# A change to a kernel

A Trainium2 kernel in raw Bass. Each change is traced through the code before it is run; then its result is given, and at the end why.

## The inputs

From the reference program:

~~~python
kernel_name = 'mk_audio_tower_d1_tok_audfeat512_r4_3da636'
_drawn_inputs = setup_inputs
def setup_inputs(seed: int=0):
    np.random.seed(seed)
    _w = jnp.asarray
    def _rec_inputs():
        import jax
        import jax.numpy as jnp
        _rk = jax.random.key(seed)
        x = -0.000392918 + 0.999932 * jax.random.normal(jax.random.fold_in(_rk, 1), (64, 125, 128), jnp.float32)
        return x
    x = _rec_inputs()
    def _L0_tok_setup():
        import jax, jax.numpy as jnp
        import numpy as np
        from jax import lax
        B, T, D = (32, 256, 128)
        UNITS, WINDOW = (128, 3)
        key = jax.random.key(seed)
        k1, k2 = jax.random.split(key)
        x = jax.random.normal(k1, (B, T, D), dtype=jnp.float32)
        kernel = jax.random.normal(k2, (WINDOW, D, UNITS * 3), dtype=jnp.float32) * 0.05
        return {'x': x, 'kernel': kernel}
    _L0_tok_all = _L0_tok_setup()
    _L0_tok_in = {k: v for k, v in _L0_tok_all.items() if k in ('kernel',)}
    del _L0_tok_all
    def _L0_attn_setup():
        import jax, jax.numpy as jnp
        import numpy as np
        BATCH, SEQ, CH, ORDER = (4, 2048, 128, 64)
        def _rtf_kernel(A, B, L):
            C = A.shape[0]
            a = jnp.concatenate([jnp.ones((C, 1), A.dtype), A], axis=-1)
            a_f = jnp.fft.rfft(a, n=L, axis=-1)
            b_f = jnp.fft.rfft(B, n=L, axis=-1)
            return jnp.fft.irfft(b_f / a_f, n=L, axis=-1)
        key = jax.random.key(seed)
        k1, k2, k3 = jax.random.split(key, 3)
        x = jax.random.normal(k1, (BATCH, SEQ, CH), dtype=jnp.float32)
        A = 0.01 * jax.random.normal(k2, (CH, ORDER), dtype=jnp.float32)
        B = 0.01 * jax.random.normal(k3, (CH, ORDER), dtype=jnp.float32)
        h0 = jnp.zeros((1,), dtype=jnp.float32)
        return {'x': x, 'A': A, 'B': B, 'h0': h0}
    _L0_attn_all = _L0_attn_setup()
    _L0_attn_in = {k: v for k, v in _L0_attn_all.items() if k in ('A', 'B', 'h0')}
    del _L0_attn_all
    def _L0_ffn_setup():
        import jax, jax.numpy as jnp
        import numpy as np
        TOP_K = 2
        key = jax.random.key(seed)
        k1, k2, k3, k4 = jax.random.split(key, 4)
        B, S, D, F, E = (4, 128, 128, 512, 16)
        hidden_states = jax.random.normal(k1, (B, S, D), dtype=jnp.float32)
        gate_weight = jax.random.normal(k2, (E, D), dtype=jnp.float32) * 0.02
        w1 = jax.random.normal(k3, (E, F, D), dtype=jnp.float32) * 0.02
        w2 = jax.random.normal(k4, (E, D, F), dtype=jnp.float32) * 0.02
        return {'hidden_states': hidden_states, 'gate_weight': gate_weight, 'w1': w1, 'w2': w2}
    _L0_ffn_all = _L0_ffn_setup()
    _L0_ffn_in = {k: v for k, v in _L0_ffn_all.items() if k in ('gate_weight', 'w1', 'w2')}
    del _L0_ffn_all
    return {'x': x, 'L0_tok_kernel': _L0_tok_in['kernel'], 'L0_attn_A': _L0_attn_in['A'], 'L0_attn_B': _L0_attn_in['B'], 'L0_attn_h0': _L0_attn_in['h0'], 'L0_ffn_gate_weight': _L0_ffn_in['gate_weight'], 'L0_ffn_w1': _L0_ffn_in['w1'], 'L0_ffn_w2': _L0_ffn_in['w2']}
def setup_inputs(seed=0):
    import zlib
    import numpy as np
    out = dict(_drawn_inputs(seed))
    spreads = {}
    factors = {'L0_attn_A': 5.213}
    for name, (base, spread) in spreads.items():
        noise = np.random.default_rng([zlib.crc32(name.encode()), seed]).standard_normal(out[name].shape)
        drawn = base * np.exp(spread * noise) if base else spread * noise
        out[name] = jnp.asarray(drawn.astype(out[name].dtype))
    for name, factor in factors.items():
        out[name] = (out[name] * factor).astype(out[name].dtype)
    return out
~~~

## The kernel

This version passes the check below. Parts that the changes do not touch are left out, as marked.

~~~python
from contextlib import ExitStack
import numpy as np
import concourse.bass as bass
from concourse import mybir
FP32 = mybir.dt.float32
FP32R = mybir.dt.float32r
BF16 = mybir.dt.bfloat16
I32 = mybir.dt.int32
ALU = mybir.AluOpType
ACT = mybir.ActivationFunctionType
AX = mybir.AxisListType
B, TIN, D = 64, 125, 128
WIN = 3
T = TIN - WIN + 1
ORDER = 64
NF = T // 2 + 1
E, FF = 16, 512
EPS = 1e-5
CB = 4
# ... lines 20 to 32 left out
HB = 8
NHB = B // HB
QB = 16
# ... lines 36 to 43 stand in the diff
UNROLL = 24
GG = 3
GSLOTS = 8
GBUF = GG * GSLOTS
QA = 2
REGS = 6
NA = -(-(2 * QA * QB * T - E * (SLOT - 1)) // SLOT) // REGS * REGS
NB = NT - NA
# ... lines 52 to 54 left out
OG = 4
ON_ACT = 16
PER_Q = ON_ACT // OG
# ... lines 58 to 103 left out
def build(nc, x, wconv, fa, fb, h0, gate, w1, w2, dft, idft, route, match, out, kpad, table):
# ... lines 105 to 109 left out
    def sem(name):
        return ctx.enter_context(nc.semaphore(name))
    with ctx:
# ... lines 113 to 117 left out
        H = sb("H", [128, B, D])
        XN = sb("XN", [128, B, D])
# ... lines 120 to 128 left out
        def carve(*dims, dt=FP32):
            n = int(np.prod(dims))
            words = n if dt != BF16 else (n + 1) // 2
            part = arena[:, used[0]:used[0] + words]
            used[0] += words
            assert used[0] <= ARENA, used[0]
            if dt != FP32:
                part = part.bitcast(dt)[:, 0:n]
            if len(dims) == 2:
                part = part.rearrange("p (a b) -> p a b", a=dims[0])
            if len(dims) == 3:
                part = part.rearrange("p (a b c) -> p a b c", a=dims[0], b=dims[1])
# ... lines 141 to 151 left out
        x2T = carve(2, 4, T)
# ... lines 153 to 155 left out
        mm2 = carve(3, B)
        ve2 = carve(B)
        rs2 = carve(B)
# ... lines 159 to 170 left out
        at = used[0]
# ... lines 172 to 195 left out
        at = E * FF
# ... lines 197 to 207 left out
        mx = gl0[:, 0:2 * B].rearrange("p (n b) -> p n b", n=2)
        wgt = gl1[:, 0:3 * B].rearrange("p (n b) -> p n b", n=3)
# ... lines 210 to 217 left out
        ident = sb("ident", [128, 128])
# ... lines 219 to 237 left out
        oneb = sb("oneb", [128, 128], BF16)
# ... lines 239 to 249 left out
        P = [pb(f"P{n}") for n in range(8)]
        PG, PX, PH, PR, PW = P[0:3], P[3], (P[4], P[5]), P[5:7], P[7]
        PK = (P[4], P[7], P[7], P[7])
        PT = P[4]
        PRT = P[5]
        XP = (P[0], P[1], P[2], P[3], P[6], P[7])
# ... lines 256 to 263 stand in the diff
                MATCH_AT[q, a], at_ring = at_ring, at_ring + 1
        for m in range(12, E):
            W1_AT[m], at_ring = at_ring, at_ring + 1
# ... lines 267 to 321 left out
        ve2_ready = sem("ve2_ready")
        rstd2 = sem("rstd2")
# ... lines 324 to 329 stand in the diff
        diff_ready = sem("diff_ready")
        wgt_ready = sem("wgt_ready")
        onehot = sem("onehot")
        bits_ready = sem("bits_ready")
        ring_read = sem("ring_read")
        ring_mm = sem("ring_mm")
# ... lines 336 to 342 left out
        eid_mm = sem("eid_mm")
        eid_ready = sem("eid_ready")
# ... lines 345 to 364 left out
        xr = x.rearrange("(n b) t d -> n t b d", b=CB)
        w1r = w1.rearrange("e (q p) d -> p e q d", p=128)
# ... lines 367 to 373 stand in the diff
        def row_of(n):
            return XN[:, n] if n < UNROLLED else rows[(n - UNROLLED) % GBUF]
# ... lines 376 to 378 left out
        def store(queue, n):
            queue.wait_ge(mixed, n + 1)
            for lo, hi in ((0, SPLIT), (SPLIT, T)):
                queue.dma_start(ov[lo:hi, 4 * n:4 * n + 4], H[lo:hi, 4 * n:4 * n + 4]).then_inc(out_done, 16)
        block = ctx.enter_context(nc.Block())
        @block.sync
        def _(sp):
            def load_x(c):
                for lo, hi in ((0, SPLIT), (SPLIT, TIN)):
                    sp.dma_start(xin[lo:hi, c % XBUF], xr[c, lo:hi]).then_inc(x_in[c % XBUF], 16)
            wr = wconv.rearrange("w d n -> d w n")
            def load_wk(g):
                sp.dma_start(wk[:, :, g * D:(g + 1) * D], wr[:, :, g * D:(g + 1) * D]).then_inc(wk_in[g], 16)
# ... lines 392 to 396 left out
            sp.dma_start(ab[:, 0], fa).then_inc(ab_in, 16)
            sp.dma_start(ab[:, 1], fb).then_inc(ab_in, 16)
            sp.dma_start(dft_sb[:], dft).then_inc(ab_in, 16)
            sp.dma_start(idft_sb[:], idft).then_inc(ab_in, 16)
            sp.dma_start(h0c[:], bass.AP(h0.tensor, 0, [[0, 128], [1, 1]])).then_inc(ab_in, 16)
            sp.dma_start(gate_in[:], gate).then_inc(ab_in, 16)
            for n in range(2, XBUF):
                load_x(n)
            sp.dma_start(route_sb[:], route).then_inc(const_in, 16)
            sp.dma_start(match_in[:], match).then_inc(const_in, 16)
            sp.wait_ge(pool_const, 1)
            sp.dma_start(table[0:TROW, :], zero[:, 0:D]).then_inc(zero_out, 16)
            sp.dma_start(bass.AP(table.tensor, (TROW + T) * D, [[TROW * D, B], [1, (TROW - T) * D]]),
                         zero[0:B, 0:(TROW - T) * D]).then_inc(zero_out, 16)
            def load_piece(q):
                if q >= 2:
                    sp.wait_ge(hank_ready, q - 1)
                sp.dma_start(stage[:, q % 2], hankel(q)).then_inc(stage_in[q % 2], 16)
            for c in range(2, NCH):
                if c + 2 < NCH:
                    sp.wait_ge(x_transposed, c + 3 - XBUF)
                    load_x(c + 2)
                if c == HLAG:
                    sp.wait_ge(kpad_out, 16)
# ... lines 421 to 425 left out
            sp.wait_ge(conv_mm, HRES * HP // CG)
            sp.dma_start(w1raw[:, E // 2:E], w1r[:, E // 2:E]).then_inc(w1_in[0], 16)
            sp.wait_ge(conv_mm, NCG)
            sp.dma_start(w1raw[:, 0:E // 2], w1r[:, 0:E // 2]).then_inc(w1_in[1], 16)
            tv = table[TROW:, :].rearrange("(b t) d -> t b d", t=TROW)[0:T]
            def write_table(g):
# ... lines 432 to 437 stand in the diff
            def clear(m, lo, hi):
                sp.wait_ge(ring_mm, W1_AT[m] + 1)
                sp.dma_start(esum[:, lo * FF:hi * FF],
                             bass.AP(table.tensor, 0, [[0, 128], [1, (hi - lo) * FF]])).then_inc(esum_zero, 16)
            for g in range(QA):
                write_table(g)
            sp.wait_ge(zero_out, 32)
# ... lines 445 to 453 stand in the diff
                store(sp, n)
            sp.wait_ge(out_done, 4 * NHB * 16)
        @block.gpsimd
        def _(pool):
            pool.memset(onef[:], 1.0)
            pool.memset(oneb[:], 1.0)
# ... lines 460 to 464 left out
            pool.affine_select(out=ident[:], in_=onef[:], compare_op=ALU.is_equal, fill=0.0, base=0,
# ... lines 466 to 490 left out
            nc.gpsimd.tensor_scalar(cmat[:], ident[:], 1.0 / D, None, ALU.subtract).then_inc(pool_const, 1)
            same8 = same_in.unsqueeze(1).to_broadcast([128, 8, E])
            pool.wait_ge(const_in, 32)
            nc.gpsimd.tensor_scalar(matchb[:], match_in[:], 1.0, None, ALU.mult).then_inc(match_ok, 1)
# ... lines 495 to 504 left out
            nc.gpsimd.tensor_scalar(rankb[:], rank_in, 1.0, None, ALU.mult).then_inc(pool_const, 1)
            def rstd_of(g):
                pool.wait_ge(ve2_ready, g + 1)
                qb = slice(g * QB, (g + 1) * QB)
                nc.gpsimd.tensor_tensor(rs2[0:T, qb], ve2[0:T, qb], mhalf[0:T], ALU.pow).then_inc(rstd2, 1)
# ... lines 510 to 533 left out
            pool.wait_ge(table_out[0], 2 * QA * 16)
            pool.wait_ge(zero_out, 32)
            for g, (first, count) in enumerate(GROUPS):
                if g >= EARLY_GROUPS:
                    pool.wait_ge(group_mm, g - (GSLOTS if g >= EARLY_GROUPS + GSLOTS else EARLY_GROUPS) + 1)
                for n in range(first, first + count):
                    if n == QA * QB:
                        pool.wait_ge(table_out[1], 2 * (NQ - QA) * 16)
# ... lines 542 to 549 left out
            for i, e in enumerate(in_parts):
# ... lines 551 to 553 left out
                nc.gpsimd.tensor_tensor(suml[:, i % 2], esum[:, e * FF:(e + 1) * FF], sumh[:, i % 2].bitcast(FP32),
                                        ALU.subtract).then_inc(sum_low, 1)
        @block.tensor
        def _(pe):
            def x_transposes(c, k, nth):
                pe.wait_ge(x_in[k], 32 * (nth + 1))
# ... lines 560 to 564 left out
            def gate_products(g, k, wpart, xpart, place):
                for w in range(WIN):
                    mm = nc.tensor.matmul(PG[g][:, 0:NV], wpart[:, w, g * D:(g + 1) * D], xpart[:, k, w:w + NV],
                                          start=(place == 0 and w == 0), stop=(place == 2 and w == WIN - 1))
                return mm
            def gates(c, k):
                pe.wait_ge(xl_ready, c + 1)
                for g in range(3):
# ... lines 573 to 575 left out
                    for place, (wpart, xpart) in enumerate(((wh, xh), (wh, xl), (wl, xh))):
                        mm = gate_products(g, k, wpart, xpart, place)
                    mm.then_inc(gate_mm, 1)
# ... lines 579 to 584 stand in the diff
                    pe.wait_ge(H_ready, c - 1)
                for q in range(CB):
                    mm = nc.tensor.transpose(PH[k][0:T, q * D:(q + 1) * D], hT[:, k, q * T:(q + 1) * T], ident[:])
                mm.then_inc(h_transposed, 1)
            def w1_transposes(m):
                e = (m + E // 2) % E
                pe.wait_ge(w1_in[m // (E // 2)], 16)
                pe.wait_ge(ring_read, W1_AT[m] - 1)
                for q in range(4):
# ... lines 594 to 610 stand in the diff
            def counts_behind(q, lo, hi):
                if lo == 0:
                    pe.wait_ge(count_ready, q)
# ... lines 614 to 616 left out
                for c in range(lo, hi):
                    nc.tensor.matmul(PK[q][0:T, :], spread(c, T), samef[:].unsqueeze(1).to_broadcast([128, 4, 128]),
                                     start=(c == 0), stop=False)
# ... lines 620 to 625 stand in the diff
                                          start=True, stop=True)
                mm.then_inc(count_mm, 1)
                nc.tensor.matmul(bank[0:T, :], trib[0:T, 0:T], mask[0:T, q].unsqueeze(1).to_broadcast([T, 2, QW]),
                                 start=(q == 0), stop=False)
                pe.wait_ge(count_ready, q + 1)
                for h in range(2):
                    nc.tensor.matmul(both[:, :, h * 128:(h + 1) * 128], spread(2 * q + h, T),
                                     befb[:].unsqueeze(1).to_broadcast([128, 2, 128]), start=False, stop=False)
                nc.tensor.matmul(both[:, :, 128:256], spread(2 * q, T),
                                 samef[:].unsqueeze(1).to_broadcast([128, 2, 128]), start=False, stop=False)
                nc.tensor.matmul(bank[0:T, :], identb[0:T, 0:T], OH[0:T, q].rearrange("p k b e -> p (k b e)"),
                                 start=False, stop=True).then_inc(rank_mm, 1)
                base = P[q][:, 4:6]
                nc.tensor.matmul(base, oneb[0:1, :], biasb[0:1, :], start=True, stop=False)
                for c in range(2 * q):
                    nc.tensor.matmul(base, samef[:], spread(c, 2), start=False, stop=False)
                nc.tensor.matmul(P[q][:, 5:6], samef[:], cntP[:, 2 * q:2 * q + 1], start=False, stop=False)
                nc.tensor.matmul(base, befb[:], cntP[:, 2 * q:2 * q + 2], start=False, stop=True).then_inc(base_mm, 1)
# ... lines 644 to 649 stand in the diff
                        pe.wait_ge(ring_read, MATCH_AT[q, n // OG] + 1)
                    b, k = n // 2, n % 2
                    mm = nc.tensor.matmul(P[q][:, QW + b * E:QW + (b + 1) * E], ohl[q % 2][0:T, n],
                                          OHc[0:T, q % 2, k * QW + b * E:k * QW + (b + 1) * E], start=(k == 0),
# ... lines 654 to 667 stand in the diff
                                     start=True, stop=True).then_inc(ring_mm, 1)
# ... lines 669 to 674 stand in the diff
                mm.then_inc(VT_mm, 1)
            pe.wait_ge(pool_const, 1)
# ... lines 677 to 746 left out
            def totals(nth, chunks):
                for c in range(chunks):
# ... lines 749 to 754 stand in the diff
                pe.wait_ge(ends_ready, nth)
# ... lines 756 to 761 stand in the diff
                        mm = nc.tensor.matmul(bank[:, 0:HBs.shape[-1]], part[:, c], HBs[:, k, c],
                                              start=(c == 0 and k == 0), stop=(c == chunks - 1 and k == 1))
                mm.then_inc(code_mm, 1)
            def g_transposes(g, landed, sources):
# ... lines 766 to 768 left out
                for j, src in enumerate(sources):
                    mm = nc.tensor.transpose(PT[:, j * SLOT:(j + 1) * SLOT], src, ident[:])
# ... lines 771 to 783 left out
            def load_experts(parity, block):
                pe.load(words[parity], eid[0:1, bass.ds(block, 1)])
            def expert(n, bank, stat, k, signal):
# ... lines 787 to 790 left out
                elif n == 4:
                    pe.wait_ge(ring_read, MATCH_AT[NQ - 1, PER_Q - 1] + 1)
# ... lines 793 to 798 left out
            def expert_of(n):
                if n % REGS == 0 and n + REGS < NT:
                    if n + 2 * REGS > NA:
                        pe.wait_ge(eid_ready, 2)
                    load_experts((n // REGS + 1) % 2, n // REGS + 1)
                g = next(i for i, (first, count) in enumerate(GROUPS) if first <= n < first + count)
                pe.wait_ge(GT_ready, g + 1)
# ... lines 806 to 828 stand in the diff
            pick_transposes(0)
            matches(1)
            picks(1)
            pick_transposes(1)
# ... lines 833 to 850 stand in the diff
            for c in range(NCHUNK):
                nc.tensor.matmul(count_at, spread(c, 128), samef[:, 0:E], start=(c == 0), stop=(c == NCHUNK - 1))
            totals(2, NCHUNK)
            tile_base(2)
            picks(3)
            pick_transposes(3)
            for m in range(12, E):
                w1_transposes(m)
            pe.wait_ge(idx_ready, 1)
            transposes_of(0)
            pe.wait_ge(eid_ready, 1)
            load_experts(0, 0)
            tile_experts(2, NB)
            codes(2, P[7], HBB, NCHUNK, 4 * QA)
            pe.wait_ge(ring_read, W1_AT[E - 1] + 1)
            for n in range(UNROLLED):
                if n % GG == 0:
                    transposes_of(n // GG + 1)
                expert_of(n)
                if n in RT_AT:
                    pe.wait_ge(R_ready, 1)
                    h = RT_AT.index(n)
                    if h == 0:
                        pe.wait_ge(ring_read, MATCH_AT[NQ - 1, PER_Q - 1] + 1)
                    else:
                        pe.wait_ge(RT_low, h)
                    for k in range(4):
                        b = (4 * h + k) * HB
                        mm = nc.tensor.transpose(PRT[:, k * T:(k + 1) * T],
                                                 L[0:T, b:b + HB].rearrange("p b e -> p (b e)"), ident[0:T, 0:T])
                    mm.then_inc(RT_mm, 1)
            with pe.Fori(0, PASSES) as i:
                for j in range(GSLOTS):
# ... lines 884 to 891 left out
                    for k in range(GG):
                        at = j * GG + k
# ... lines 894 to 907 left out
            for e in range(E):
# ... lines 909 to 913 left out
                else:
# ... lines 915 to 917 left out
                    nc.tensor.matmul(P[e % 4][:, :], oner[:], suml[:, k], start=False, stop=True).then_inc(hsum_mm, 1)
# ... lines 919 to 938 left out
        def _(act):
# ... lines 940 to 948 left out
            def copy_xT(c, k, first):
# ... lines 950 to 952 left out
                nc.scalar.copy(xh[:, k], PX[:, 0:XW]).then_inc(xh_ready, 1)
# ... lines 954 to 958 left out
            def copy_w1T(m):
                e = (m + E // 2) % E
                act.wait_ge(ring_mm, W1_AT[m] + 1)
                if m == 0:
                    act.wait_ge(zero_out, 32)
                    act.wait_ge(match_ok, 1)
                nc.scalar.copy(w1T[:, e * FF:(e + 1) * FF], PR[W1_AT[m] % 2][:, :]).then_inc(ring_read, 1)
            def filters(q, k, nth):
                act.wait_ge(stage_in[k], 16 * (nth + 1))
# ... lines 968 to 971 left out
                nc.scalar.copy(dst, stage[:, k, :, ::-1]).then_inc(hank_ready, 1)
# ... lines 973 to 978 left out
            nc.scalar.copy(abT[:].rearrange("p a c -> p (a c)"), PW[0:ORDER, 0:256]).then_inc(filt_ev, 1)
# ... lines 980 to 1015 left out
            nc.scalar.copy(gateT[:, 0:E], PW[:, 0:E]).then_inc(gateT_ready, 1)
            def norm2(b):
                g = b // QB
                act.wait_ge(nmr_ready, g + 1)
                a = nc.scalar.activation(XN[0:T, b], H[0:T, b], ACT.Identity, bias=nmr[0:T, b:b + 1],
                                         scale=rs2[0:T, b:b + 1])
# ... lines 1022 to 1031 stand in the diff
                    act.wait_ge(const_in, 32)
                if q >= 2:
                    act.wait_ge(pick_mm, q - 1)
                nc.scalar.mul(OHc[0:T, q % 2], OH[0:T, q].rearrange("p k b e -> p (k b e)"),
                              code_t[0:T]).then_inc(OHc_ready, 1)
            def copy_V(q):
# ... lines 1038 to 1040 left out
                nc.scalar.copy(Vs[:], P[q][:, QW:2 * QW]).then_inc(V_ready, 1)
            def copy_bits(q):
                act.wait_ge(bits_mm, q + 1)
                if q >= 1:
                    act.wait_ge(ring_mm, MATCH_AT[q - 1, PER_Q - 1] + 1)
                nc.scalar.copy(bitsT[:], PK[q][:, 0:T]).then_inc(bitsT_ready, 1)
            def low_onehots(q):
                if q >= 2:
                    act.wait_ge(pick_mm, q - 1)
                for a in range(PER_Q):
                    act.wait_ge(ring_mm, MATCH_AT[q, a] + 1)
                    nc.scalar.activation(ohl[q % 2][0:T, a * OG:(a + 1) * OG].rearrange("p n s -> p (n s)"),
                                         PR[MATCH_AT[q, a] % 2][0:T, :], ACT.Relu,
                                         bias=below[0:T]).then_inc(ring_read, 1)
            for n in range(7):
                copy_x2T(n)
            for n in range(7, 12):
# ... lines 1058 to 1079 stand in the diff
            def copy_GT(g, bank):
                act.wait_ge(group_mm, g + 1)
                copy_PT(bank, GG)
# ... lines 1083 to 1088 left out
            def silus_past(g):
                copy_of(g + 1)
                for n in range(GROUPS[g - 1][0] + 1 if g else 0, GROUPS[g][0] + 1):
                    silu_of(n)
                    if n in RT_AT:
                        h = RT_AT.index(n)
# ... lines 1095 to 1119 stand in the diff
            nc.scalar.activation(wgt[0:T, 2], wgt[0:T, 0], ACT.Sigmoid, scale=-1.0).then_inc(wgt_ready, 1)
            for g in range(UNROLLED // GG):
                silus_past(g)
# ... lines 1123 to 1128 left out
            def last_copy(nth):
                act.wait_ge(last_transposed, nth)
                copy_PT((TRIPLES + nth) % 2, 1)
# ... lines 1132 to 1141 left out
            for i, e in enumerate(in_parts):
                if i >= 2:
                    act.wait_ge(hsum_mm, in_parts[i - 2] + 1)
                nc.scalar.copy(sumh[:, i % 2], esum[:, e * FF:(e + 1) * FF]).then_inc(sum_high, 1)
            act.wait_ge(y_transposed, 1)
            for b in range(HB):
                nc.scalar.mul(yh[:, b], P[4][:, 0:128], bmask[:, b:b + 1]).then_inc(yh_ready, 1)
# ... lines 1149 to 1151 left out
        def _(dve):
            v = nc.vector
            def moments(st, m, ve, done, count, ready):
# ... lines 1155 to 1160 left out
                v.tensor_scalar(m[:, 2], m[:, 2], 1.0 / D, EPS, ALU.mult, ALU.add).then_inc(done, 1)
                dve.wait_ge(done, count + 2)
                v.tensor_scalar(m[:, 0], m[:, 0], 0.5, None, ALU.mult).then_inc(done, 1)
                v.tensor_tensor(ve, m[:, 1], m[:, 2], ALU.add).then_inc(ready, 1)
            def cell_sums(c, k):
                v.scalar_tensor_tensor(out=cc[:, k], in0=fg[:, k], scalar=-1.0, in1=zg[:, k],
                                       op0=ALU.add, op1=ALU.mult).then_inc(cell_step, 1)
# ... lines 1168 to 1170 left out
                v.tensor_tensor_scan(cc[:, k], fg[:, k], cc[:, k], 0.0, ALU.mult, ALU.subtract).then_inc(cell_step, 1)
            def cell_out(c, k):
# ... lines 1173 to 1175 left out
                v.tensor_tensor(hT[:, k], cc[:, k], og[:, k], ALU.mult).then_inc(h_ready, 1)
# ... lines 1177 to 1180 left out
            def H_of(c, q):
                at = c * CB + q
# ... lines 1183 to 1194 left out
            def norm(c, k):
                dve.wait_ge(rstd1, c + 1)
                for q in range(CB):
                    at = c * CB + q
# ... lines 1199 to 1202 left out
            def low_part(c, k):
                dve.wait_ge(xh_ready, c + 1)
                v.tensor_tensor(xl[:, k], PX[:, 0:XW], xh[:, k].bitcast(FP32), ALU.subtract).then_inc(xl_ready, 1)
            for g in range(3):
# ... lines 1207 to 1212 left out
                v.tensor_tensor(wl[:, :, n], wk[:, :, n], wh[:, :, n].bitcast(FP32), ALU.subtract).then_inc(wsplit, 1)
# ... lines 1214 to 1288 left out
            def bn(b):
                a = v.bn_stats(st2[0:T, b], H[0:T, b])
                if b % QB == QB - 1:
                    a.then_inc(bn2, 1)
            def moments2(g):
                qb = slice(g * QB, (g + 1) * QB)
                st, m = st2[0:T, qb], mm2[0:T, :, qb]
                dve.wait_ge(bn2, 3 * g + 1)
                v.tensor_tensor(m[:, 1], st[:, :, 1], st[:, :, 4], ALU.subtract)
                v.tensor_tensor(m[:, 2], st[:, :, 2], st[:, :, 5], ALU.add)
                v.tensor_tensor(m[:, 0], st[:, :, 1], st[:, :, 4], ALU.add).then_inc(bn2, 1)
                dve.wait_ge(bn2, 3 * g + 2)
                v.scalar_tensor_tensor(out=m[:, 1], in0=m[:, 1], scalar=0.25, in1=m[:, 1], op0=ALU.mult, op1=ALU.mult)
                v.tensor_scalar(m[:, 0], m[:, 0], 0.5, None, ALU.mult)
                v.tensor_scalar(m[:, 2], m[:, 2], 1.0 / D, EPS, ALU.mult, ALU.add).then_inc(bn2, 1)
                dve.wait_ge(bn2, 3 * g + 3)
                v.tensor_tensor(ve2[0:T, qb], m[:, 1], m[:, 2], ALU.add).then_inc(ve2_ready, 1)
            def shift(g):
                dve.wait_ge(rstd2, g + 1)
                qb = slice(g * QB, (g + 1) * QB)
                v.scalar_tensor_tensor(out=nmr[0:T, qb], in0=mm2[0:T, 0, qb], scalar=-1.0, in1=rs2[0:T, qb],
                                       op0=ALU.mult, op1=ALU.mult).then_inc(nmr_ready, 1)
# ... lines 1311 to 1315 left out
            def top2(q, between):
                def then(ins, i):
                    rs[0] += 1
                    ins.then_inc(route_step, 1)
                    between(i)
                    dve.wait_ge(route_step, rs[0])
                def each(part):
                    return part.unsqueeze(2).to_broadcast([T, QB, E])
                rk = rankb[0:T].unsqueeze(1).to_broadcast([T, QB, E])
                qb = slice(q * QB, (q + 1) * QB)
                given = P[q][0:T, 0:QW].rearrange("p (b e) -> p b e", b=QB)
                rest = LW[0:T, q % 2]
                dve.wait_ge(logits_mm, 4 * q + 4)
                for k, src in enumerate((given, rest)):
                    pick, best, first = OH[0:T, q, k], mx[0:T, k, qb], firstb[0:T, k]
                    then(v.tensor_reduce(best, src, AX.X, ALU.max), 6 * k)
                    then(v.tensor_tensor(pick, src, each(best), ALU.is_equal), 6 * k + 1)
                    then(v.tensor_tensor(pick, pick, rk, ALU.mult), 6 * k + 2)
                    then(v.tensor_reduce(first, pick, AX.X, ALU.max), 6 * k + 3)
                    a = v.tensor_tensor(pick, rk, each(first), ALU.is_equal)
                    then(a, 6 * k + 4)
                    if k == 0:
                        then(v.scalar_tensor_tensor(out=rest, in0=pick, scalar=NEG, in1=given, op0=ALU.mult,
                                                    op1=ALU.add), 5)
                both = mask[0:T, q].rearrange("p (b e) -> p b e", b=QB)
                v.tensor_tensor(both, OH[0:T, q, 0], OH[0:T, q, 1], ALU.add).then_inc(mask_ready, 1)
            def counts(q):
                dve.wait_ge(count_mm, q + 1)
                v.tensor_copy(cntP[:, 2 * q:2 * q + 2], P[q][:, 0:2]).then_inc(count_ready, 1)
# ... lines 1345 to 1374 left out
            def placed(q):
                dve.wait_ge(VT_mm, q + 1)
                for h in range(2):
                    c = 2 * q + h
                    src = P[q][:, h * 128:(h + 1) * 128]
                    v.scalar_tensor_tensor(out=VTa[:, c], in0=iotb[:, 0:128], scalar=Rlo[:, c:c + 1], in1=src,
                                           op0=ALU.is_ge, op1=ALU.mult)
                    v.scalar_tensor_tensor(out=VTb[:, c], in0=iotb[:, 0:128], scalar=Rlo[:, c:c + 1], in1=src,
                                           op0=ALU.is_lt, op1=ALU.mult).then_inc(VT_ready, 1)
            def nothing(i):
                pass
            dve.wait_ge(pool_const, 4)
            for b in range(2 * QB):
                bn(b)
                if b == QB - 1:
                    moments2(0)
            moments2(1)
            def more_stats(g):
                def between(i):
                    lo = g * QB + (4 * i + 2) // 3
# ... lines 1395 to 1403 stand in the diff
                step(v.tensor_scalar(tiles_i[:, 1:2], tiles_i[:, 0:1], 7, None, ALU.arith_shift_right))
                if nth == 1:
                    v.tensor_copy(tiles_f[:, 0:1], tiles_i[:, 1:2])
                    v.tensor_copy(tilesb[:, 0:1], tiles_i[:, 1:2]).then_inc(tiles_ready, 1)
                else:
                    step(v.tensor_copy(tiles_f[:, 1:2], tiles_i[:, 1:2]))
                    v.tensor_tensor(tilesb[:, 1:2], tiles_f[:, 1:2], taken[:], ALU.subtract).then_inc(tiles_ready, 1)
            def tile_ends(n):
                v.scalar_tensor_tensor(out=ends[:, 0:n], in0=iotb[0:E - 1, 0:n], scalar=tend[0:E - 1, 0:1],
                                       in1=pow16[0:E - 1, 0:n], op0=ALU.is_ge, op1=ALU.mult).then_inc(ends_ready, 1)
# ... lines 1414 to 1431 left out
            def tile_onehots(HBs, c):
                n = HBs.shape[-1]
                for k in range(2):
                    v.tensor_scalar(HBs[:, k, c], iotb[:, 0:n], RX[:, k, c:c + 1], code_b[:, c:c + 1],
                                    ALU.is_equal, ALU.mult).then_inc(HB_ready, 1)
            def experts_of_tiles(nth, lo, n):
                dve.wait_ge(eid_mm, nth)
                word = slice(lo // REGS, (lo + n) // REGS)
                step(v.tensor_reduce(eidf[0:1, word], eid_at[nth - 1].rearrange("p (n k) -> p n k", k=REGS), AX.X, ALU.add))
                v.tensor_copy(eid[0:1, word], eidf[0:1, word]).then_inc(eid_ready, 1)
            def index_list(nth, bank, lo, n):
                dve.wait_ge(code_mm, nth)
                at = idx[:, lo:lo + n]
                step(v.tensor_scalar(at, bank[:, 0:n].bitcast(I32), 16, None, ALU.arith_shift_right))
                v.tensor_scalar(at, at, float((127 - EXPO - 1) * TROW), own_row, ALU.subtract, ALU.max).then_inc(idx_ready, 1)
            words = [dve.alloc_register(f"dve_experts{k}") for k in range(2)]
            place = dve.alloc_register("dve_place")
            def load_experts(parity, block):
                dve.load(words[parity], eid[0:1, bass.ds(block, 1)])
            def accumulate(n, bank, k):
# ... lines 1452 to 1457 left out
                at = esum[:, bass.ds(first, FF)]
                v.tensor_tensor(at, at, bank[:, :], ALU.add).then_inc(esum_step, 1)
            def add_tile(n):
                if n == 0:
                    dve.wait_ge(esum_zero, 64)
                if n % REGS == 0 and n + REGS < NT:
                    if n + 2 * REGS > NA:
                        dve.wait_ge(eid_ready, 2)
# ... lines 1466 to 1478 left out
            places_in_list(2 * QA, ALU.is_ge)
            low_onehots(1, 0)
            low_onehots(1, 1)
            for c in range(2 * QA):
                tile_onehots(HBA, c)
            placed(0)
            placed(1)
            index_list(1, P[4], 0, NA)
            tile_ends(NA)
            top2(2, more_stats(2))
            for b in range(2 * QB + (4 * 11 + 2) // 3, 3 * QB):
                bn(b)
# ... lines 1491 to 1498 stand in the diff
                if i in (7, 9):
# ... lines 1500 to 1530 stand in the diff
            for n in range(16):
                add_tile(n)
            dve.wait_ge(wgt_ready, 1)
            dve.wait_ge(pick_mm, NQ)
            by_quarter = [a[0:T].rearrange("p (q b) e -> p q b e", q=NQ) for a in (L, Ltmp)]
            for k, dst in enumerate(by_quarter):
                w = wgt[0:T, 1 + k].rearrange("p (q b) -> p q b", q=NQ).unsqueeze(3).to_broadcast([T, NQ, QB, E])
                step(v.tensor_tensor(dst, OH[0:T, :, k], w, ALU.mult))
                add_tile(16 + k)
            v.tensor_tensor(L[0:T], L[0:T], Ltmp[0:T], ALU.add).then_inc(R_ready, 1)
            for n in range(18, UNROLLED):
                add_tile(n)
                if n in RT_AT:
                    h = RT_AT.index(n)
                    dve.wait_ge(RT_high, h + 1)
                    v.tensor_tensor(xl[:, h, 0:4 * T], PRT[:, 0:4 * T], xh[:, h, 0:4 * T].bitcast(FP32),
                                    ALU.subtract).then_inc(RT_low, 1)
# ... lines 1548 to 1555 left out
            for e in range(E):
# ... lines 1557 to 1559 left out
                v.tensor_tensor_reduce(out=junk[e % 2], in0=w2_sb[:, e], in1=P[e % 4][:, :], scale=1.0, scalar=0.0,
                                       op0=ALU.mult, op1=ALU.add, accum_out=y[:, e:e + 1]).then_inc(y_step, 1)
            dve.wait_ge(y_step, E)
            v.tensor_tensor(yrep[:], y.unsqueeze(1).to_broadcast([128, HB, E]),
                            small[:, 1].unsqueeze(1).to_broadcast([128, HB, E]), ALU.mult).then_inc(y_step, 1)
# ... lines 1565 to 1571 left out
            for n in range(2 * NHB):
                dve.wait_ge(mix_mm, n + 1)
                hv = H[0:T, 4 * n:4 * (n + 1)].rearrange("p b c -> p (b c)")
                v.tensor_tensor(hv, P[n % 4][0:T, :], hv, ALU.add).then_inc(mixed, 1)
# ... lines 1576 to 1594 left out
~~~

## The check

Each version is built for the chip and then run in the instruction-level simulator with its race detector on. The run must end, and the outputs must be finite and agree with the reference within bounds. A version can fail by a data race, a semaphore race, a deadlock, NaN or inf, wrong values, a read of memory that it has not written, or a refusal by the build. The simulator fills memory that was never written with NaN and refuses most reads of bytes that still belong to an earlier tile. The race detector takes semaphore waits and drains, with what follows from them, as order. Queue order serves between TensorE's matmuls and transposes, except in the row-tile case below; on another engine it does not order a compute instruction's write after an earlier compute instruction's read, whatever the distance. It also counts as data races, when nothing orders them, two engines on one PSUM bank and 32-partition quadrant, reads included; two matmuls from different row tiles of one tiling mode into one bank and quadrant; and two Pool instructions in which different Q7 cores both read or both write the same 16 partitions, the cores being counted from each operand's start partition. A wait on an engine's compute instruction covers its earlier compute instructions. Most reads of SBUF or PSUM bytes last written under another tensor's name are refused, padding included.

## Change 1, to the kernel above

~~~diff
--- before.py
+++ after.py
@@ -36,8 +36,10 @@
 NQ = B // QB
 QW = QB * E
 NORM_POOL = (8, 8, 0, 0)
-NORM_ACT = [list(range(q * QB, (q + 1) * QB - NORM_POOL[q])) for q in range(NQ)]
+NORM_DVE = (0, 0, 0, 6)
+NORM_ACT = [list(range(q * QB, (q + 1) * QB - NORM_POOL[q] - NORM_DVE[q])) for q in range(NQ)]
 NCHUNK = 2 * NQ
+X2_FIRST = 13
 SLOT = 128
 NTOK = B * T
 NT = (2 * NTOK + E * (SLOT - 1)) // SLOT
@@ -256,8 +258,12 @@
         total_at, base_at, count_at = P[2][:, 400:401], P[2][:, 402:403], P[2][:, 384:384 + E]
         eid_at = (P[0][0:1, 408:408 + NA], P[2][0:1, 408:408 + NB])
         W1_AT, MATCH_AT = {}, {}
-        at_ring = 2 * NHB
-        for part, q in ((range(0, 2), 0), ((), 1), (range(2, 10), 2), (range(10, 12), 3)):
+        X2_AT = list(range(X2_FIRST))
+        at_ring = X2_FIRST
+        for part, q in (((), 0), ((), 1), (range(0, 10), 2), (range(10, 12), 3)):
+            if q == 2:
+                X2_AT += range(at_ring, at_ring + 2 * NHB - X2_FIRST)
+                at_ring += 2 * NHB - X2_FIRST
             for m in part:
                 W1_AT[m], at_ring = at_ring, at_ring + 1
             for a in range(PER_Q):
@@ -324,6 +330,7 @@
         nmr_ready = sem("nmr_ready")
         xn2_act = sem("xn2_act")
         xn2_pool = sem("xn2_pool")
+        xn2_dve = sem("xn2_dve")
         logits_mm = sem("logits_mm")
         route_step = sem("route_step")
         mask_ready = sem("mask_ready")
@@ -367,7 +374,7 @@
         FILT_LAST = 12
         W1_FIRST = 12
         RT_AT = (23, 26)
-        RSTD_AT = (8, 18)
+        RSTD_AT = (7, 19)
         in_parts = list(range(3, E, 2))
         def expert_bank(n):
             return XP[n % len(XP)]
@@ -432,6 +439,8 @@
                 sp.wait_ge(xn2_act, g + 1)
                 if NORM_POOL[g]:
                     sp.wait_ge(xn2_pool, g + 1)
+                if NORM_DVE[g]:
+                    sp.wait_ge(xn2_dve, 1)
                 for lo, hi in ((0, SPLIT), (SPLIT, T)):
                     sp.dma_start(tv[lo:hi, g * QB:(g + 1) * QB],
                                  XN[lo:hi, g * QB:(g + 1) * QB]).then_inc(table_out[g // QA], 16)
@@ -445,9 +454,9 @@
             clear(7, 8, 16)
             write_table(2)
             clear(11, 0, 4)
-            write_table(3)
             clear(13, 4, 6)
             clear(15, 6, 8)
+            write_table(3)
             sp.wait_ge(group_mm, EARLY_GROUPS)
             sp.dma_start(w2_sb, w2.rearrange("e d f -> d e f")).then_inc(w2_in, 16)
             for n in range(0, 2 * NHB, 2):
@@ -579,6 +588,11 @@
             def keep_warm(bank, n):
                 for _ in range(n):
                     nc.tensor.matmul(bank[:, 0:128], onef[:], onef[:], start=True, stop=True)
+            def stay_warm(n, wide=False):
+                place = P[1][:, :] if wide else P[3][:, 256:512]
+                cols = oneb[:].unsqueeze(1).to_broadcast([128, 4 if wide else 2, 128])
+                for _ in range(n):
+                    nc.tensor.matmul(place, oneb[:], cols, start=True, stop=True)
             def h_transposes(c, k, first):
                 pe.wait_ge(h_ready, c + 1)
                 if not first:
@@ -594,17 +608,18 @@
                     mm = nc.tensor.transpose(PR[W1_AT[m] % 2][:, q * 128:(q + 1) * 128], w1raw[:, e, q], ident[:])
                 mm.then_inc(ring_mm, 1)
             def logits(n):
-                pe.wait_ge(ring_read, n + 1)
+                pe.wait_ge(ring_read, X2_AT[n] + 1)
                 bank, at = P[n // 4], (n % 4) * 64
                 for q in range(4):
                     mm = nc.tensor.matmul(bank[0:T, at + q * E:at + q * E + WARM], x2T[:, n % 2, q], gateT[:, 0:WARM],
                                           start=True, stop=True)
                 mm.then_inc(logits_mm, 1)
             def x2_transposes(n):
-                if n >= 2:
-                    pe.wait_ge(ring_read, n - 1)
+                at = X2_AT[n]
+                if at >= 2:
+                    pe.wait_ge(ring_read, at - 1)
                 for q in range(4):
-                    mm = nc.tensor.transpose(PR[n % 2][:, q * T:(q + 1) * T], H[0:T, 4 * n + q], ident[0:T, 0:T])
+                    mm = nc.tensor.transpose(PR[at % 2][:, q * T:(q + 1) * T], H[0:T, 4 * n + q], ident[0:T, 0:T])
                 mm.then_inc(ring_mm, 1)
             def spread(c, n):
                 return cntP[:, c:c + 1].to_broadcast([128, n])
@@ -620,6 +635,7 @@
             def ranks(q):
                 bank = PK[q]
                 both = bank[0:T, :].rearrange("p (k n) -> p k n", k=2)
+                stay_warm((0, 4, 2, 1)[q], q >= 2)
                 pe.wait_ge(mask_ready, q + 1)
                 for h in range(2):
                     mm = nc.tensor.matmul(P[q][:, h:h + 1], mask[0:T, q, h * 128:(h + 1) * 128], oneb[0:T, 0:1],
@@ -644,6 +660,8 @@
             def picks(q):
                 pe.wait_ge(OHc_ready, q + 1)
                 for n in range(2 * QB):
+                    if n == ON_ACT - OG:
+                        stay_warm(3 if q < 2 else 1, q >= 2)
                     if n >= ON_ACT:
                         pe.wait_ge(onehot, q * ((2 * QB - ON_ACT) // OB) + (n - ON_ACT) // OB + 1)
                     else:
@@ -654,14 +672,20 @@
                                           stop=(k == 1))
                 mm.then_inc(pick_mm, 1)
             def bit_transposes(q):
+                stay_warm((5, 6, 8, 4)[q], q >= 2)
                 pe.wait_ge(bits_ready, q + 1)
                 if q >= 1:
                     pe.wait_ge(bitsT_ready, q)
                 nc.tensor.transpose(PK[q][:, 0:T], bits_f[0:T], ident[0:T, 0:T]).then_inc(bits_mm, 1)
             def matches(q):
+                stay_warm((4, 3, 1, 5)[q], q >= 2)
                 pe.wait_ge(bitsT_ready, q + 1)
                 for a in range(PER_Q):
                     at = MATCH_AT[q, a]
+                    if a == 2 and q == 0:
+                        tile_base(1)
+                    if a == 2 and q != 2:
+                        stay_warm(3 if q == 3 else 5, q == 3)
                     pe.wait_ge(ring_read, at - 1)
                     part = slice(a * OG * BITS, (a + 1) * OG * BITS)
                     nc.tensor.matmul(PR[at % 2][0:T, :], bitsT[part, :], matchb[part, :],
@@ -669,6 +693,7 @@
                     if q == 2 and a >= 1:
                         counts_behind(3, 2 * (a - 1), 2 * a)
             def pick_transposes(q):
+                stay_warm(2 if q >= 2 else 4, q >= 2)
                 pe.wait_ge(V_ready, q + 1)
                 for h in range(2):
                     mm = nc.tensor.transpose(P[q][:, h * 128:(h + 1) * 128], Vs[:, h * 128:(h + 1) * 128], ident[:])
@@ -749,6 +774,8 @@
                     mm = nc.tensor.matmul(total_at, samef[:], cntP[:, c:c + 1], start=(c == 0), stop=(c == chunks - 1))
                 mm.then_inc(total_mm, 1)
             def tile_base(nth):
+                if nth == 2:
+                    stay_warm(4, True)
                 pe.wait_ge(tiles_ready, nth)
                 nc.tensor.matmul(base_at, befe[:], tilesb[:, nth - 1:nth], start=True, stop=True).then_inc(tile_base_mm, 1)
             def tile_experts(nth, n):
@@ -756,6 +783,8 @@
                 nc.tensor.matmul(eid_at[nth - 1], onef[0:E - 1, 0:1], ends[:, 0:n], start=True, stop=True).then_inc(eid_mm, 1)
             def codes(nth, bank, HBs, chunks, before):
                 for c in range(chunks):
+                    if c >= chunks - 2:
+                        stay_warm((2 if c == chunks - 2 else 1) * (2 if nth == 1 else 1), nth == 2)
                     pe.wait_ge(VT_ready, c + 1)
                     for k, part in enumerate((VTa, VTb)):
                         pe.wait_ge(HB_ready, before + 2 * c + k + 1)
@@ -806,23 +835,19 @@
                 j = n - GROUPS[g][0]
                 signal = last_mm if n >= NT - REGS else group_mm if j == 0 else None
                 expert(n, expert_bank(n), GTs[:, g % 2, j * SLOT:(j + 1) * SLOT], n, signal)
-            for n in range(2 * NHB):
+            for n in range(X2_FIRST):
                 x2_transposes(n)
                 if n == 10:
                     ranks(0)
-                if n == 13:
+                if n == 12:
                     counts_behind(1, 0, 2)
-                if n == 14:
-                    ranks(1)
-                    totals(1, 2 * QA)
                 if n >= 1:
                     logits(n - 1)
-            logits(2 * NHB - 1)
+            ranks(1)
+            totals(1, 2 * QA)
+            logits(X2_FIRST - 1)
             pe.wait_ge(match_ok, 1)
-            for m in range(0, 2):
-                w1_transposes(m)
             bit_transposes(0)
-            tile_base(1)
             matches(0)
             picks(0)
             bit_transposes(1)
@@ -833,18 +858,23 @@
             codes(1, P[4], HBA, 2 * QA, 0)
             counts_behind(2, 0, 4)
             tile_experts(1, NA)
-            for m in range(2, 8):
+            for n in range(X2_FIRST, 2 * NHB):
+                x2_transposes(n)
+                if n > X2_FIRST:
+                    logits(n - 1)
+            logits(2 * NHB - 1)
+            for m in range(0, 5):
                 w1_transposes(m)
             ranks(2)
-            for m in range(8, 10):
+            for m in range(5, 10):
                 w1_transposes(m)
             bit_transposes(2)
             matches(2)
             picks(2)
+            ranks(3)
             pick_transposes(2)
             for m in range(10, 12):
                 w1_transposes(m)
-            ranks(3)
             bit_transposes(3)
             matches(3)
             pe.wait_ge(VT_ready, 6)
@@ -1022,10 +1052,10 @@
                 if b == NORM_ACT[g][-1]:
                     a.then_inc(xn2_act, 1)
             def copy_x2T(n):
-                act.wait_ge(ring_mm, n + 1)
+                act.wait_ge(ring_mm, X2_AT[n] + 1)
                 if n >= 2:
                     act.wait_ge(logits_mm, n - 1)
-                nc.scalar.copy(x2T[:, n % 2].rearrange("p b t -> p (b t)"), PR[n % 2][:, 0:4 * T]).then_inc(ring_read, 1)
+                nc.scalar.copy(x2T[:, n % 2].rearrange("p b t -> p (b t)"), PR[X2_AT[n] % 2][:, 0:4 * T]).then_inc(ring_read, 1)
             def code_OH(q):
                 act.wait_ge(mask_ready, q + 1)
                 if q == 0:
@@ -1058,22 +1088,22 @@
                 for b in NORM_ACT[0][2 * (n - 7):2 * (n - 6)]:
                     norm2(b)
                 copy_x2T(n)
-            for n in range(12, 16):
-                if n == 14:
-                    code_OH(0)
-                for b in NORM_ACT[1][2 * (n - 12):2 * (n - 11)]:
-                    norm2(b)
-                copy_x2T(n)
+            copy_x2T(12)
+            code_OH(0)
+            for b in NORM_ACT[1][:4]:
+                norm2(b)
             code_OH(1)
-            for m in range(0, 2):
-                copy_w1T(m)
             copy_bits(0)
             low_onehots(0)
             copy_V(0)
+            for b in NORM_ACT[1][4:]:
+                norm2(b)
             copy_bits(1)
             low_onehots(1)
             copy_V(1)
-            for m in range(2, 8):
+            for n in range(X2_FIRST, 2 * NHB):
+                copy_x2T(n)
+            for m in range(0, 5):
                 copy_w1T(m)
             def copy_PT(bank, count):
                 nc.scalar.copy(GTs[:, bank, 0:count * SLOT], PT[:, 0:count * SLOT]).then_inc(GT_ready, 1)
@@ -1095,25 +1125,27 @@
                         act.wait_ge(RT_mm, h + 1)
                         nc.scalar.copy(xh[:, h, 0:4 * T], PRT[:, 0:4 * T]).then_inc(RT_high, 1)
             code_OH(2)
-            for m in range(8, 10):
+            for m in range(5, 10):
                 copy_w1T(m)
             copy_bits(2)
             low_onehots(2)
+            for b in NORM_ACT[2][:2]:
+                norm2(b)
             copy_V(2)
+            code_OH(3)
             for m in range(10, 12):
                 copy_w1T(m)
-            for b in NORM_ACT[2]:
-                norm2(b)
-            code_OH(3)
             copy_bits(3)
             low_onehots(3)
-            for b in NORM_ACT[3][:6]:
+            for b in NORM_ACT[2][2:8]:
                 norm2(b)
             copy_V(3)
-            for b in NORM_ACT[3][6:]:
+            for b in NORM_ACT[2][8:]:
                 norm2(b)
             for m in range(12, E):
                 copy_w1T(m)
+            for b in NORM_ACT[3]:
+                norm2(b)
             copy_of(0)
             act.wait_ge(diff_ready, 2)
             nc.scalar.activation(wgt[0:T, 1], wgt[0:T, 0], ACT.Sigmoid)
@@ -1395,9 +1427,10 @@
                     for b in range(lo, min(g * QB + (4 * i + 6) // 3, (g + 1) * QB)):
                         bn(b)
                 return between
-            top2(0, nothing)
-            shift(0)
-            shift(1)
+            def shifts(i):
+                if i in (2, 8):
+                    shift(i // 8)
+            top2(0, shifts)
             def tile_counts(nth):
                 dve.wait_ge(total_mm, nth)
                 step(v.tensor_scalar(tiles_i[:, 0:1], total_at, float((nth - 1) * (SLOT - 1)), None, ALU.add))
@@ -1491,8 +1524,6 @@
             counts(2)
             moments2(2)
             experts_of_tiles(1, 0, NA)
-            dve.wait_ge(eid_ready, 1)
-            load_experts(0, 0)
             def between(i):
                 if i == 5:
                     places(2)
@@ -1500,31 +1531,36 @@
                     low_onehots(2, (i - 7) // 2)
                 if i == 10:
                     shift(2)
-                if i not in (5, 7, 9):
-                    for b in range(3 * QB + 2 * i, min(3 * QB + 2 * i + 2, 4 * QB)):
-                        bn(b)
             top2(3, between)
             counts(3)
-            for b in [58, 59, 62, 63]:
+            v.tensor_tensor(wgt[0:T, 0], mx[0:T, 0], mx[0:T, 1], ALU.subtract).then_inc(diff_ready, 1)
+            for b in range(3 * QB, 3 * QB + 6):
                 bn(b)
-            moments2(3)
-            v.tensor_tensor(wgt[0:T, 0], mx[0:T, 0], mx[0:T, 1], ALU.subtract).then_inc(diff_ready, 1)
             places(3)
             placed(2)
             low_onehots(3, 0)
+            for b in range(3 * QB + 6, 4 * QB):
+                bn(b)
+            moments2(3)
             dve.wait_ge(total_mm, 2)
             step(v.tensor_scalar(small[:, 0], count_at, 1.0, None, ALU.max))
             tile_counts(2)
             low_onehots(3, 1)
-            shift(3)
             second_list()
             places_in_list(NCHUNK, ALU.is_lt)
             dve.wait_ge(code_mm, 1)
             for c in range(NCHUNK):
                 tile_onehots(HBB, c)
+            shift(3)
+            placed(3)
             experts_of_tiles(2, NA, NB)
-            placed(3)
+            for b in range(4 * QB - NORM_DVE[3], 4 * QB):
+                a = v.tensor_scalar(XN[0:T, b], H[0:T, b], mm2[0:T, 0, b:b + 1], rs2[0:T, b:b + 1],
+                                    ALU.subtract, ALU.mult)
+            a.then_inc(xn2_dve, 1)
             index_list(2, P[7], NA, NB)
+            dve.wait_ge(eid_ready, 1)
+            load_experts(0, 0)
             dve.wait_ge(diff_ready, 1)
             v.tensor_tensor(wgt[0:T, 0], wgt[0:T, 0], rs2[0:T], ALU.mult).then_inc(diff_ready, 1)
             step(v.reciprocal(small[:, 1], small[:, 0]))
~~~

### Trace

1. Hunks in order.
- NORM_DVE moves b=58..63 from ScalarE to VectorE, so NORM_ACT[3] is 48..57. X2_FIRST=13.
- X2_AT and W1_AT renumber the PR ring (P[5], P[6]).
- New semaphore `xn2_dve`; RSTD_AT goes from (8, 18) to (7, 19).
- write_table(3) gains a wait and moves after clears 13 and 15.
- `stay_warm` writes P[3][:,256:512] or all of P[1]. It is added in ranks, picks, bit_transposes, matches, pick_transposes, tile_base(2) and codes.
- logits, x2_transposes and copy_x2T use X2_AT. tile_base(1) moves into matches(0).
- The PE order delays x2 13..15 and advances ranks(3). The ScalarE order follows, with norm2 calls spread out.
- VectorE: shifts go inside top2(0); bn, moments2(3), shift(3), placed(3) and load_experts move; a new norm writes XN.

2. Ring numbers. x2 0..12 take 0..12, MATCH q0 13..16, q1 17..20, x2 13..15 take 21..23, and w1 0..9 take 24..33. MATCH q2 takes 34..37, w1 10,11 take 38,39, MATCH q3 40..43, w1 12..15 44..47. PE issues x2 0..12, matches(0), matches(1), x2 13..15, w1 0..4, w1 5..9, matches(2), w1 10..11, matches(3), w1 12..15. ScalarE copies in the same order. Both counters therefore match the numbering.

3. Slot reuse in the ring. x2_transposes(13) has at=21 and waits `ring_read` 20, so index 19, the last user of bank 1, has been read. First trips: at=2 waits 1. Last: w1(15) at 47 waits 46. logits(13) waits X2_AT+1=22. copy_x2T(13) waits `logits_mm` 12, so logits(11) has finished with x2T slot 1.

4. Does the narrow `stay_warm` damage logits in P[3]? logits(12..15) start at columns 0, 64, 128 and 192, and top2(3) reads columns 0..255. Only logits(12) precedes some of the warm writes. `start=True` clears bits over the bank, but the Trainium skill's PSUM page says data are kept; logits are complete single matmuls, so nothing accumulates there. The warm columns start at 256. Top2(3) waits `logits_mm` 16, after the last narrow write in codes(1) on the PE queue. Closed for VectorE too.

5. First narrow write: stay_warm(4) in ranks(1), against earlier users of P[3] as PX. Those readers are the convolution phase, and logits(12) previously wrote the same bank nearby with no wait of its own on P[3]. Whole-sequence H is already being transposed, and the PE has waited for mask and count results. The waits at lines 677 to 746 are left out; no printed line shows an open reader.

6. Wide `stay_warm` overwrites P[1], first in ranks(2). Who still reads P[1]? copy_V(1) is closed by `pe.wait_ge(V_ready, q + 1)` in pick_transposes(1). placed(1) increments VT_ready to 4, and codes(1) waits up to c=3, value 4; that covers its earlier VTa reads as well. places(1) precedes placed(1). No P[1] group is open: picks(2) and picks(3) use P[2] and P[3], codes(2) uses P[7], and counts_behind uses P[7]. Expert n=1 takes P[1] later on the same PE queue.

7. Operands of `stay_warm`: oneb is bf16 [128,128], broadcast to 4x128 or 2x128, giving 512 or 256 fp32 columns, at most one bank. `oneb` is set by Pool before `pool_const`, which PE waits for. All 128 rows are used, so no new row tile appears.

8. tile_base(1) at a==2 of matches(0): can it deadlock? tiles_ready 1 needs total_mm 1, issued after ranks(1), which is earlier. Matches a=0,1 need ring_read 12 and 13, met by copy_x2T(12), and bitsT_ready from copy_bits(0). ScalarE reaches that after code_OH(1) (mask_ready 2) and four norms (nmr_ready 2). shift(1) runs at i=8 of top2(0), and `between` is called with 2 and 8, giving shift(0) and shift(1). No cycle. P[2] column 402 is written before top2(2) reads P[2], since `index_list(1, P[4], 0, NA)`, which waits `code_mm` 1, comes first on VectorE.

9. ranks(3) before pick_transposes(2). mask_ready 4 needs top2(3), whose insertions need ranks(2) results, pick_mm and rstd2 3. None needs pick_transposes(2). counts_behind(3) covers chunks 0..5 during matches(2), so P[7] holds an open group that ranks(3) continues; between them picks(2) writes P[2] and the warm products P[1]. While copy_V(2) reads P[2], ranks(3) touches P[3] and P[7] only. code_OH(3) needs pick_mm 2, already met.

10. rstd2 chain. moments2(2) still precedes top2(3); moments2(3) now follows placed(2), which needs VT_mm 3 from PE. PE does not wait for group 3 statistics there. Where Pool uses RSTD_AT is left out; 7 and 8 fall in one triple of tiles, as do 18 and 19. No printed wait makes that position circular.

11. bn coverage of the last quarter: 48..53 then 54..63, sixteen in all, and bn(63) increments bn2 before moments2(3) waits 10. The diff of mx moves after counts(3), when top2(3)'s maxima have been waited through route_step.

12. New VectorE norm. The ACT form is H*rs2 - mean*rs2, and the new one is (H-mean)*rs2, the same. mm2[:,0] is halved before the increment awaited at bn2 12; rs2 comes from Pool under rstd2 4 in shift(3), earlier on this queue. Scalars are [T,1], both fp32, all starting at partition 0. XN 58..63 is not written by ScalarE any more, and NORM_POOL[3] is 0. write_table(3) waits `xn2_act` 4 and `xn2_dve` 1; the last instruction's increment covers all six. Pool's tile writes into XN from tile 32 wait for table_out[1].

13. SP order: clear(15) waits ring_mm 48, which does not depend on write_table(3).

14. Moved w1 copies: `zero_out` and `match_ok` waits move later on ScalarE with copy_w1T(0). PE still waits match_ok before matches, which orders low_onehots. Whether zero shares bytes with bitsT, ohl or Vs is left out; the wait stands with w1T's first write.

15. VectorE tail: placed(3) needs VT_mm 4, issued before tile_experts(2) on PE; its VT_ready feeds codes(2). load_experts(0,0) reads eid after eid_ready 1 and before add_tile(0). Register contents are unchanged.

16. Weighing: the riskiest access is the wide warm write over P[1]; it is closed by `pe.wait_ge(VT_ready, c + 1)` in codes(1). The ring renumbering agrees on both queues. The remaining doubt lies in left-out Pool and aliasing lines. A pass is forecast.

Verdict before the run: it passes the check (chance of passing: 82 in 100).

### Result

The version failed with a data race.

~~~text
PsumBankConflict: PSUM bank conflict (core 0): PE WRITE(P2) and the earlier DVE READ(P2) both use PSUM bank 2, partitions 0-31, and nothing orders them: the earlier instruction is DVE instruction #621 and engine PE is only synchronized with DVE instructions through #620.
Prior Instruction I-6034 : DVE TensorReduce wait:S[eid_mm]>=2 out=[dt.float32@arena_set+8906:[[10128, 1], [1, 16]]] in=[dt.float32@P2_set+408:[[512, 1], [6, 16], [1, 6]]] op=AluOpType.add axis=AxisListType.X  update:S[route_step]++1
Current Instruction I-2416 :  PE Matmult out=[dt.float32@P2_set:[[512, 128], [1, 512]]] in=[dt.float32@w1T_set:R[PE_tmp_2414][[8192, 128], [1, 512]], dt.float32@arena_set+1280:[[10128, 128], [1, 128]]] start_tensor_calc=True stop_tensor_calc=True tile_size=(128, 128) tile_position=(0, 0) 
~~~

## Trying a fix

The earlier access is VectorE's reduce in `experts_of_tiles(2, NA, NB)`: it waits `eid_mm` 2 and reads `eid_at[1]`, P[2] from column 408. The current one is a matmul with a w1T operand writing all of P[2], so an expert product in XP[2], likely tile 2. PE is ordered through VectorE #620, one short of reduce #621. In the kernel before the change `placed(3)` followed the reduce, and its last `VT_ready`, 8, awaited in `codes(2, ...)`, covered it. The change puts `placed(3)` first. Of `eid_ready`, PE awaits only 1 before tile 0; the wait for 2 in `expert_of` comes with later blocks. A repair can order the reduce before the expert products. Swapping these two calls does so without another wait; no other PSUM read lies between them.

~~~diff
--- before.py
+++ after.py
@@ -1553,6 +1553,6 @@
                 tile_onehots(HBB, c)
             shift(3)
+            experts_of_tiles(2, NA, NB)
             placed(3)
-            experts_of_tiles(2, NA, NB)
             for b in range(4 * QB - NORM_DVE[3], 4 * QB):
                 a = v.tensor_scalar(XN[0:T, b], H[0:T, b], mm2[0:T, 0, b:b + 1], rs2[0:T, b:b + 1],
~~~

The wait for `VT_ready` 8 in `codes(2, ...)` again covers the reduce, and every expert product follows on PE's queue. No cycle arises: `tile_experts(2, NB)` stands before `codes(2, ...)` and does not need `placed(3)`. Counts and space stay as they were. `shift(3)` and the VectorE norms keep their new places. The remaining risk is a second fault hidden so far, likely in the new XN writes or in left-out waits; it weighs less than the closed fault. Chance of passing: 83 in 100.

The patched version passed the check.

The run confirms that the restored order closes the conflict and the check finds no second fault behind it; the patched version was not run on a chip. The patch cures the fault and gives up one part of the change, `placed(3)` ahead of the reduce. A `pe.wait_ge(eid_ready, 2)` before the expert loop would have kept that part, untested. "likely tile 2" rests on left-out lines of `expert`.

## Why change 1 failed

The deciding rule comes from the check: a wait on an engine's compute instruction covers its earlier compute instructions, not later ones. Before the change the reduce stood ahead of `placed(3)`, so `pe.wait_ge(VT_ready, c + 1)` at c = 7 protected it. With NA = 42, the `eid_ready` 2 wait in `expert_of` comes at n = 36 at the earliest.

A chip is exposed too: the write covers the bytes being read, and the Trainium skill's PSUM page reports a hardware error and wrong reads for such overlap.

The trace in hindsight. Step 15 missed the fault. It visited the right lines: "placed(3) needs VT_mm 4, issued before tile_experts(2) on PE; its VT_ready feeds codes(2)". It looked only for a deadlock and a stale register, and never asked which reads had been covered because they stood before `placed(3)`.

The diff prints the removed `placed(3)` below `experts_of_tiles(2, NA, NB)` and the added one above it. `eid_at` names P[2], and `XP` holds P[2] as its third bank. In the printed lines the reduce then has no later VectorE increment that PE waits on before expert 2; some lines of `expert` are left out, and the message shows that no wait there covers the reduce.

Step 16 then ranked the wide warm write over P[1] as the riskiest access, although the read of P[2] had lost its cover. The counts ring_mm 48 and bn2 12 recount correctly. Step 9 has a slip without effect: `ranks(3)` does not touch "P[3] and P[7] only", because its `stay_warm` call also writes P[1].

To carry over. When a change reorders calls on one engine, list the reads and writes that another engine's wait covered only because they came before the increment. For each, find a wait that still orders it before the other engine's conflicting access; in PSUM, any access to the same bank and quadrant conflicts.
